# A change to a kernel

A Trainium2 kernel in raw Bass. Each change is traced through the code before it is run; then its result is given, and at the end why.

## The inputs

The reference program's inputs, by name, type and shape:

~~~text
L0_attn_x: float32 [1, 4096, 256]
L0_attn_rms_w: float32 [256]
L0_attn_W_in: float32 [256, 1024]
L0_attn_conv_w: float32 [512, 1, 4]
L0_attn_conv_b: float32 [512]
L0_attn_W_x: float32 [512, 544]
L0_attn_W_dt: float32 [512, 512]
L0_attn_A_log: float32 [512, 16]
L0_attn_W_out: float32 [512, 256]
L0_ffn_w1: float32 [8, 256, 704]
L0_ffn_w3: float32 [8, 256, 704]
L0_ffn_w2: float32 [8, 704, 256]
~~~

## The kernel

This version passes the check below.

~~~python
import concourse.bass as bass
from concourse import mybir
from contextlib import ExitStack
f32 = mybir.dt.float32
bf16 = mybir.dt.bfloat16
ALU = mybir.AluOpType
ACT = mybir.ActivationFunctionType
def mamba_moe_layer(nc, x, rms_w, W_in, conv_w, conv_b, W_x, W_dt, A_log, W_out, w1, w3, w2, out):
    T, D = x.shape[1], x.shape[2]
    DI, N = A_log.shape
    TAPS = conv_w.shape[2]
    E, _, FF = w1.shape
    P = 128
    TC = T // E
    NT = TC // P
    KD = D // P
    ND = DI // P
    HALO = TAPS - 1
    NG = 2
    GPD = N // NG
    Q = ND * GPD
    NS = Q * NG
    RING = 4
    SUMS = 4
    LAG = 4
    OWN = (9, 12, 20)
    SG = 4
    FT = FF // P
    FR = FF - FT * P
    W = 2 * N
    assert FR * 2 == P and Q % RING == 0 and Q % SUMS == 0 and TC == 512 and 3 * W <= P
    EPS = 1e-5
    ctx = ExitStack()
    with ctx:
        def sb(name, shape, dt=f32):
            return ctx.enter_context(nc.sbuf_tensor(name, shape, dt))
        def pb(name):
            return ctx.enter_context(nc.psum_tensor(name, [P, TC], f32))
        def sem(name):
            return ctx.enter_context(nc.semaphore(name))
        b_all = sb("b_all", [P, N, TC])
        c_all = sb("c_all", [P, N, TC])
        ring = sb("ring", [P, RING, NG, TC])
        sums = sb("sums", [P, SUMS, TC])
        dt_ = sb("dt_", [P, ND, TC])
        xs = sb("xs", [P, ND, TC])
        u_kept = sb("u_kept", [P, ND - 2, TC])
        sres_n = sb("sres_n", [P, ND, TC])
        sres = sb("sres", [P, ND, TC])
        xin = sb("xin", [P, NT, D])
        xT = sb("xT", [P, KD, TC])
        xpre = sb("xpre", [P, ND, HALO + TC])
        hb = sb("hb", [P, FT + 1, TC])
        x1 = sb("x1", [P, NT, D])
        xn2 = sb("xn2", [P, NT, D])
        bc_s = sb("bc_s", [3 * W, TC], bf16)
        win = sb("win", [P, KD, 2 * DI])
        wc = sb("wc", [P, ND, DI])
        wbc = sb("wbc", [P, ND, 3, W])
        wout = sb("wout", [P, ND, D])
        cdiag = sb("cdiag", [P, ND, TAPS - 1, P])
        w13 = sb("w13", [P, KD, 2, FT * P])
        w13t = sb("w13t", [P, KD, P])
        w2s = sb("w2s", [P, FT + 1, D])
        ident = sb("ident", [P, P])
        pick = sb("pick", [3 * W, W], bf16)
        a_neg = sb("a_neg", [P, ND, N])
        cw = sb("cw", [P, ND, TAPS])
        cb = sb("cb", [P, ND])
        rw = sb("rw", [P, KD])
        state = sb("state", [P, Q, NG])
        bn = sb("bn", [P, NT, 6])
        mv = sb("mv", [P, NT, 2])
        bn2 = sb("bn2", [P, NT, 6])
        mv2 = sb("mv2", [P, NT, 2])
        st = sb("st", [P, 11, NT])
        kept = sb("kept", [P, 2, 2, NT])
        st2 = sb("st2", [P, 4, NT])
        consts = sb("consts", [P, 6, NT])
        taken = sb("taken", [1, 1])
        bc_r = xn2[0:3 * W, 0:NT // 2, :].rearrange("p b d -> p (b d)")
        up_t = xn2[:, NT // 2:NT, :].rearrange("p b d -> p (b d)")
        wx_ld = hb[:, :, :].rearrange("p a b -> p (a b)")[:, 0:ND * (DI + W)].rearrange("p (k n) -> p k n", k=ND)
        wxT = ring[:, :, :, :].rearrange("p r g t -> p (r g) t")[:, 0:ND, :]
        wdt_ld = ring[:, :, :, :].rearrange("p r g t -> p (r g) t")[:, ND:2 * ND, :]
        ubank = pb("ubank")
        ybank = pb("ybank")
        ebank = [pb("ebank0"), pb("ebank1")]
        gbank = [pb(f"gbank{b}") for b in range(4)]
        NB = len(gbank)
        def spread_uses(*ss):
            return [("SP", SG * s + k) for s in ss for k in range(SG)]
        def uses(name, *ks):
            return [(name, k) for k in ks]
        USES = (uses("XT", *range(KD)) + spread_uses(4) + uses("IN", 0, 1) + spread_uses(5, 6) + uses("IN", 2, 3)
                + uses("M", 0) + spread_uses(7) + uses("M", 1) + uses("CV", 0) + uses("RES", 0) + uses("CV", 1) + uses("RES", 1, 2)
                + uses("CV", 2) + uses("RES", 3) + uses("CV", 3) + uses("OXT", *range(KD)) + uses("GATE", 0, 1, 2, 3, 4)
                + uses("TAIL", 0) + uses("BC", 0) + uses("UP", 0) + uses("DT", 0) + uses("UP", 1, 2) + uses("DT", 1)
                + uses("UP", 3, 4) + uses("DT", 2) + uses("DOWN", 0, 1) + uses("DT", 3) + spread_uses(0, 2, 1, 3))
        SPREADS = [(0, 0), (0, 1), (1, 0), (1, 1), (0, 2), (0, 3), (1, 2), (1, 3)]
        assert len(USES) % NB == 0
        PER = len(USES) // NB
        POS = {use: p for p, use in enumerate(USES)}
        OF_BACK = ("M", "OXT", "GATE", "TAIL", "UP", "DOWN")
        full = [sem(f"full{b}") for b in range(NB)]
        free = [sem(f"free{b}") for b in range(NB)]
        def known(i):
            return isinstance(i, int)
        def has_front(i):
            return not known(i) or i < E - 1
        def has_scan(i):
            return not known(i) or 0 <= i < E
        def has_back(i):
            return not known(i) or i >= 1
        def has_next(i):
            return not known(i) or i < E - 2
        def of_scan(use):
            return use[0] == "SP" and use[1] >= N
        def there(use, i):
            return has_scan(i) if of_scan(use) else has_back(i) if use[0] in OF_BACK else has_front(i)
        def uses_of(b, i, before=len(USES)):
            return sum(there(USES[p], i) for p in range(b, before, NB))
        lacking = [2 * PER - uses_of(b, -1) - uses_of(b, 0) for b in range(NB)]
        def nth(i, name, k):
            p = POS[name, k]
            b = p % NB
            if known(i):
                return b, lacking[b] + sum(uses_of(b, j) for j in range(-1, i)) + uses_of(b, i, p) + 1
            return b, (i + 1) * PER + p // NB + 1
        def wait_full(e, i, name, k):
            b, n = nth(i, name, k)
            e.wait_ge(full[b], n)
            return gbank[b]
        def wait_read(e, i, name, k):
            b, n = nth(i, name, k)
            e.wait_ge(free[b], n)
        def wait_free(e, i, name, k):
            b, n = nth(i, name, k)
            e.wait_ge(free[b], n - 1)
            return gbank[b]
        def wait_spread(e, c, which, n):
            k = SPREADS.index((which, n // SG)) * SG + n % SG
            wait_read(e, c if k >= N else c - 1, "SP", k)
        def filled(ins, name, k):
            ins.then_inc(full[POS[name, k] % NB], 1)
        def read_out(ins, name, k):
            ins.then_inc(free[POS[name, k] % NB], 1)
        events = []
        class Event:
            def __init__(self, name, number):
                self.sem, self.number = sem("s_" + name), number
                events.append(self)
            def wait(self, e, c, j=None):
                n = (c + 1) * self.number + (self.number if j is None else j)
                if not known(n) or n > self.number:
                    e.wait_ge(self.sem, n)
            def by(self, ins):
                ins.then_inc(self.sem, 1)
        x_in, x1_in, w13_in, w2_in, stored = (Event(n, k) for n, k in (
            ("x_in", 16), ("x1_in", 16), ("w13_in", 64), ("w2_in", 32), ("stored", 16)))
        bn_ok = Event("bn_ok", 1)
        stats = Event("stats", 1)
        scales = Event("scales", 11)
        kept_ok = Event("kept_ok", 2)
        xn_ok = Event("xn_ok", NT)
        halo_ok = Event("halo_ok", 1)
        xs_ok = Event("xs_ok", ND + 1)
        soft = Event("soft", 3 * ND)
        dt_ok = Event("dt_ok", ND)
        bc_ok = Event("bc_ok", 4)
        u_ok = Event("u_ok", ND)
        uk_ok = Event("uk_ok", ND - 2)
        sr_ok = Event("sr_ok", 1)
        bu_ok = Event("bu_ok", Q)
        e_ok = Event("e_ok", NS)
        h_ok = Event("h_ok", NS)
        st_ok = Event("st_ok", Q)
        ch_ok = Event("ch_ok", 2 * (Q - len(OWN)))
        cho_ok = Event("cho_ok", 2 * len(OWN))
        y_ok = Event("y_ok", Q)
        yg_ok = Event("yg_ok", ND)
        x1a_ok = Event("x1a_ok", NT)
        bn2_ok = Event("bn2_ok", 1)
        stats2 = Event("stats2", 1)
        scales2 = Event("scales2", 4)
        xn2_ok = Event("xn2_ok", NT)
        silu_ok = Event("silu_ok", 3)
        tail_ok = Event("tail_ok", 1)
        def wait_ch(e, c, q):
            own = sum(o <= q for o in OWN)
            if q in OWN:
                cho_ok.wait(e, c, 2 * own)
            else:
                ch_ok.wait(e, c, 2 * (q + 1 - own))
        s_ld = [sem(f"s_ld{n}") for n in range(4)]
        s_id = sem("s_id")
        s_c = sem("s_c")
        s_ca = sem("s_ca")
        s_tr = sem("s_tr")
        s_tc = sem("s_tc")
        POOL_CONSTS, DVE_CONSTS = 17, KD + ND * (TAPS - 1) + 3
        block = ctx.enter_context(nc.Block())
        def rows(t, c):
            return t[0, bass.ds(c * TC, TC), :].rearrange("(b p) d -> p b d", p=P)
        def run(e, table, group=None, before=None, always=False):
            def iteration(i):
                on = {"next": (has_next(i), i + 2), "handed": (not known(i) or i < E, i + 1), "front": (has_front(i), i + 1),
                      "scan": (has_scan(i), i), "back": (has_back(i), i - 1)}
                if has_scan(i) and before:
                    before(i)
                for q in range(Q):
                    if group and (always or has_scan(i)):
                        group(i, q)
                    for at, part, job in table:
                        if at == q and on[part][0]:
                            job(on[part][1], i)
            for _, part, job in table:
                if part == "next":
                    job(0, -2)
            iteration(-1)
            iteration(0)
            with e.Fori(1, E - 2) as i:
                iteration(i)
            for i in range(E - 2, E + 1):
                iteration(i)
        @block.sync
        def _(e):
            for ev in events:
                e.sem_inc(ev.sem, ev.number)
            for b in range(NB):
                e.sem_inc(full[b], lacking[b])
                e.sem_inc(free[b], lacking[b])
            def load_x(c):
                e.dma_start(xin[:, :, :], rows(x, c)).then_inc(x_in.sem, 16)
            def load_x1(c):
                e.dma_start(x1[:, :, :], rows(x, c)).then_inc(x1_in.sem, 16)
            def load_w13(c):
                for j, w in enumerate((w1, w3)):
                    src = w[bass.ds(c, 1), :, :].rearrange("a (k p) f -> p (a k) f", p=P)
                    e.dma_start(w13[:, :, j, :], src[:, :, 0:FT * P]).then_inc(w13_in.sem, 16)
                    e.dma_start(w13t[:, :, j * FR:(j + 1) * FR], src[:, :, FT * P:FF]).then_inc(w13_in.sem, 16)
            def load_w2(c):
                e.dma_start(w2s[:, 0:FT, :], w2[bass.ds(c, 1), 0:FT * P, :].rearrange("a (k p) d -> p (a k) d", p=P)).then_inc(w2_in.sem, 16)
                e.dma_start(w2s[P - FR:P, FT:FT + 1, :], w2[bass.ds(c, 1), FT * P:FF, :].rearrange("a p d -> p a d")).then_inc(w2_in.sem, 16)
            load_x(0)
            e.dma_start(cw[:, :, :], conv_w.rearrange("(d p) a k -> p d (a k)", p=P)).then_inc(s_ld[0], 16)
            e.dma_start(cb[:, :], conv_b.rearrange("(d p) -> p d", p=P), allow_slow_non_contiguous=True).then_inc(s_ld[0], 16)
            e.dma_start(rw[:, :], rms_w.rearrange("(d p) -> p d", p=P), allow_slow_non_contiguous=True).then_inc(s_ld[0], 16)
            e.dma_start(a_neg[:, :, :], A_log.rearrange("(d p) n -> p d n", p=P)).then_inc(s_ld[0], 16)
            e.dma_start(wx_ld, W_x.rearrange("(k p) n -> p k n", p=P)).then_inc(s_ld[1], 16)
            e.dma_start(win[:, :, :], W_in.rearrange("(k p) n -> p k n", p=P)).then_inc(s_ld[3], 16)
            e.dma_start(wdt_ld, W_dt.rearrange("(k p) n -> p k n", p=P)).then_inc(s_ld[2], 16)
            e.dma_start(wout[:, :, :], W_out.rearrange("(k p) n -> p k n", p=P)).then_inc(s_ld[3], 16)
            load_x1(0)
            load_w13(0)
            load_w2(0)
            def next_x(i):
                xs_ok.wait(e, i + 1, ND)
                load_x(i + 2)
            def back(i):
                if not known(i) or i < E:
                    wait_full(e, i, "UP", FT - 1)
                    load_w13(i)
                    wait_full(e, i, "DOWN", NT // 2 - 1)
                    load_w2(i)
                wait_read(e, i, "DOWN", NT // 2 - 1)
                e.dma_start(rows(out, i - 1), x1[:, :, :]).then_inc(stored.sem, 16)
                stored.wait(e, i - 1)
                if not known(i) or i < E:
                    load_x1(i)
            next_x(-1)
            next_x(0)
            with e.Fori(1, E - 2) as i:
                next_x(i)
                back(i)
            for i in range(E - 2, E + 1):
                back(i)
        @block.gpsimd
        def _(e):
            made = [0]
            def step(ins):
                made[0] += 1
                ins.then_inc(s_id, 1)
                e.wait_ge(s_id, made[0])
            step(e.memset(ident[:, :], 0.0))
            step(e.affine_select(out=ident[:, :], in_=ident[:, :], compare_op=ALU.not_equal, fill=1.0,
                                 base=0, pattern=[[-1, P]], channel_multiplier=1))
            for n, value in enumerate((-0.5, EPS, -1.0, 1.0, 0.0, 0.0)):
                step(e.memset(consts[:, n, :], value))
            step(e.memset(pick[:, :], 0.0))
            step(e.memset(state[:, :, :], 0.0))
            step(e.memset(xpre[:, :, 0:HALO], 0.0))
            step(e.memset(st[:, :, :], 0.0))
            step(e.memset(kept[:, :, :, :], 0.0))
            for r in range(3):
                step(e.affine_select(out=pick[:, :], in_=pick[:, :], compare_op=ALU.not_equal, fill=1.0,
                                     base=-r * W, pattern=[[-1, W]], channel_multiplier=1))
            step(e.memset(taken[:, :], 0.0))
            assert made[0] == POOL_CONSTS
            mhalf, eps, minus, one, zero = (consts[:, n, :] for n in range(5))
            zeros = consts[:, 4:6, :]
            def hand_on(c, i):
                if not known(c) or c < E:
                    scales.wait(e, c)
                x1a_ok.wait(e, c - 2)
                kept_ok.by(e.tensor_tensor(kept[:, 1, :, :], kept[:, 0, :, :], zeros, ALU.add))
                kept_ok.wait(e, c, 1)
                if not known(c) or c < E:
                    kept_ok.by(e.tensor_tensor(kept[:, 0, :, :], st[:, 9:11, :], zeros, ALU.add))
            def front(c, i):
                j = [0]
                def then(ins):
                    j[0] += 1
                    scales.by(ins)
                    scales.wait(e, c, j[0])
                m, v = mv[:, :, 0], mv[:, :, 1]
                ve, r, vr, ms, mse, r2, s, nm, bs, br, rp = (st[:, n, :] for n in range(11))
                stats.wait(e, c)
                xn_ok.wait(e, c - 1)
                kept_ok.wait(e, c - 1)
                then(e.tensor_tensor(ve, v, eps, ALU.add))
                then(e.tensor_tensor(r, ve, mhalf, ALU.pow))
                then(e.tensor_tensor(vr, v, r, ALU.mult))
                then(e.tensor_tensor(ms, vr, r, ALU.mult))
                then(e.tensor_tensor(mse, ms, eps, ALU.add))
                then(e.tensor_tensor(r2, mse, mhalf, ALU.pow))
                then(e.tensor_tensor(s, r, r2, ALU.mult))
                then(e.tensor_tensor(nm, m, minus, ALU.mult))
                then(e.tensor_tensor(bs, nm, s, ALU.mult))
                then(e.tensor_tensor(br, nm, r, ALU.mult))
                then(e.tensor_tensor(rp, r, one, ALU.add))
            def group(c, q):
                if q in OWN:
                    return
                slot, n = ring[:, q % RING, :, :], q % GPD * NG
                st_ok.wait(e, c, q + 1)
                if q < GPD:
                    for k in range(n, n + NG):
                        wait_spread(e, c, 1, k)
                ch_ok.by(e.tensor_tensor(slot, slot, c_all[:, n:n + NG, :], ALU.mult))
                ch_ok.wait(e, c, 2 * (q - sum(o < q for o in OWN)) + 1)
                y_ok.wait(e, c, q - SUMS + 1)
                ch_ok.by(e.tensor_tensor(sums[:, q % SUMS, :], slot[:, 0, :], slot[:, 1, :], ALU.add))
            def back(c, i):
                def then(ins, j):
                    scales2.by(ins)
                    scales2.wait(e, c, j)
                stats2.wait(e, c)
                xn2_ok.wait(e, c - 1)
                then(e.tensor_tensor(st2[:, 0, :], mv2[:, :, 1], eps, ALU.add), 1)
                then(e.tensor_tensor(st2[:, 1, :], st2[:, 0, :], mhalf, ALU.pow), 2)
                then(e.tensor_tensor(st2[:, 2, :], mv2[:, :, 0], minus, ALU.mult), 3)
                then(e.tensor_tensor(st2[:, 3, :], st2[:, 2, :], st2[:, 1, :], ALU.mult), 4)
            table = [(9, "back", back), (24, "handed", hand_on), (24, "next", front)]
            run(e, table, group)
        @block.vector
        def _(e):
            e.wait_ge(s_ld[1], 16)
            for r in range(3):
                e.tensor_copy(wbc[:, :, r, :], wx_ld[:, :, DI:DI + W]).then_inc(s_c, 1)
            for j in range(ND):
                e.wait_ge(s_tr, j + 1)
                e.tensor_copy(wxT[:, j, :], gbank[j][:, :]).then_inc(s_tc, 1)
            e.wait_ge(s_ld[0], 64)
            e.wait_ge(s_ld[3], 32)
            for k in range(KD):
                e.tensor_scalar(win[:, k, :], win[:, k, :], rw[:, k:k + 1], None, ALU.mult).then_inc(s_c, 1)
            e.wait_ge(s_id, POOL_CONSTS)
            for d in range(ND):
                for k in range(TAPS - 1):
                    e.tensor_scalar(cdiag[:, d, k, :], ident[:, :], cw[:, d, k:k + 1], None, ALU.mult).then_inc(s_c, 1)
            for k in range(ND):
                e.wait_ge(s_tr, ND + k + 1)
                e.tensor_copy(wc[:, k, :], gbank[k][:, :]).then_inc(s_tc, 1)
            def take():
                e.tensor_copy(taken[:, :], rw[0:1, 0:1])
            def row_stats(c, src, tmp, dst, first, second):
                for b in range(NT):
                    last = e.bn_stats(tmp[:, b, :], src[:, b, :])
                first.by(last)
                first.wait(e, c)
                take()
                for b in range(NT):
                    last = e.bn_aggr(dst[:, b, :], tmp[:, b, :])
                second.by(last)
            def x_stats(c, i):
                x_in.wait(e, c)
                stats.wait(e, c - 1)
                scales.wait(e, c - 1)
                row_stats(c, xin, bn, mv, bn_ok, stats)
            def split_bc(c, i):
                bank = wait_full(e, i, "BC", 0)
                bc_ok.wait(e, c - 1)
                bc_ok.by(e.tensor_copy(bc_s[:, :], bank[0:3 * W, :]))
                bc_ok.wait(e, c, 1)
                read_out(e.tensor_tensor(bc_r, bank[0:3 * W, :], bc_s[:, :], ALU.subtract), "BC", 0)
                wait_read(e, i, "BC", 0)
                for r in (1, 2):
                    bc_ok.by(e.tensor_copy(bc_s[r * W:(r + 1) * W, :], bc_r[r * W:(r + 1) * W, :]))
                bc_ok.wait(e, c, 3)
                third = slice(2 * W, 3 * W)
                bc_ok.by(e.tensor_tensor(bc_s[third, :], bc_r[third, :], bc_s[third, :], ALU.subtract))
            def dt_of(d):
                def job(c, i):
                    soft.wait(e, c, 3 * (d + 1))
                    dt_ok.by(e.scalar_tensor_tensor(dt_[:, d, :], xpre[:, d, HALO:HALO + TC], 0.0, dt_[:, d, :], ALU.max, ALU.add))
                return job
            def convolved(d):
                def job(c, i):
                    if d < 2:
                        u_ok.wait(e, c - 1, d + 1)
                    else:
                        uk_ok.wait(e, c - 1, d - 1)
                    bank = wait_full(e, i, "CV", d)
                    read_out(e.scalar_tensor_tensor(xs[:, d, :], xpre[:, d, HALO:HALO + TC], cw[:, d, HALO:TAPS], bank[:, :], ALU.mult, ALU.add),
                             "CV", d)
                return job
            def keep_u(c, i):
                dt_ok.wait(e, c)
                u_ok.wait(e, c - 1)
                for d in range(2, ND):
                    uk_ok.by(e.tensor_tensor(u_kept[:, d - 2, :], dt_[:, d, :], xs[:, d, :], ALU.mult))
            def u_of(c, d):
                bu_ok.wait(e, c, d * GPD)
                if d < 2:
                    dt_ok.wait(e, c, d + 1)
                    xs_ok.wait(e, c, ND)
                    u_ok.by(e.tensor_tensor(ubank[:, :], dt_[:, d, :], xs[:, d, :], ALU.mult))
                else:
                    uk_ok.wait(e, c, d - 1)
                    u_ok.by(e.tensor_copy(ubank[:, :], u_kept[:, d - 2, :]))
            def bu(c, q):
                n = q % GPD * NG
                u_ok.wait(e, c, q // GPD + 1)
                wait_ch(e, *((c, q - RING) if q >= RING else (c - 1, q - RING + Q)))
                if q < GPD:
                    for k in range(n, n + NG):
                        wait_spread(e, c, 0, k)
                bu_ok.by(e.tensor_tensor(ring[:, q % RING, :, :], b_all[:, n:n + NG, :],
                                         ubank[:, :].unsqueeze(1).broadcast_to([P, NG, TC]), ALU.mult))
            def start(c):
                u_of(c, 0)
                bu(c, 0)
            def group(c, q):
                bu_ok.wait(e, c, q + 1)
                st_ok.wait(e, c - 1, q + 1)
                for n in range(NG):
                    j = q * NG + n
                    e_ok.wait(e, c, j + 1)
                    row = ring[:, q % RING, n, :]
                    h_ok.by(e.tensor_tensor_scan(row, ebank[j % 2][:, :], row, initial=state[:, q, n:n + 1],
                                                 op0=ALU.mult, op1=ALU.add))
                if q + 1 < Q:
                    if (q + 1) % GPD == 0:
                        u_of(c, (q + 1) // GPD)
                    bu(c, q + 1)
                h_ok.wait(e, c, NG * (q + 1))
                st_ok.by(e.tensor_copy(state[:, q, :], ring[:, q % RING, :, TC - 1]))
                if q in OWN:
                    slot, n = ring[:, q % RING, :, :], q % GPD * NG
                    if q == OWN[0]:
                        wait_read(e, c, "SP", 2 * N - 1)
                    st_ok.wait(e, c, q + 1)
                    cho_ok.by(e.tensor_tensor(slot, slot, c_all[:, n:n + NG, :], ALU.mult))
                    cho_ok.wait(e, c, 2 * OWN.index(q) + 1)
                    y_ok.wait(e, c, q - SUMS + 1)
                    cho_ok.by(e.tensor_tensor(sums[:, q % SUMS, :], slot[:, 0, :], slot[:, 1, :], ALU.add))
            def gated(d):
                def job(c, i):
                    y_ok.wait(e, c, GPD * (d + 1))
                    sr_ok.wait(e, c)
                    yg_ok.by(e.tensor_tensor(sres[:, d, :], ybank[:, :], sres[:, d, :], ALU.mult))
                return job
            def add_rows(name, t, ready):
                def job(c, i):
                    bank = wait_full(e, i, name, t)
                    ready.wait(e, c)
                    two = x1[:, 2 * t:2 * t + 2, :]
                    read_out(e.tensor_tensor(two, two, bank[:, :].rearrange("p (b d) -> p b d", b=2), ALU.add), name, t)
                return job
            def x1_stats(c, i):
                for t in range(NT // 2):
                    wait_read(e, i, "M", t)
                stats2.wait(e, c - 1)
                scales2.wait(e, c - 1)
                row_stats(c, x1, bn2, mv2, bn2_ok, stats2)
            def hidden(f):
                def job(c, i):
                    silu_ok.wait(e, c, 2)
                    bank = wait_full(e, i, "UP", f)
                    read_out(e.tensor_tensor(hb[:, f, :], hb[:, f, :], bank[:, :], ALU.mult), "UP", f)
                return job
            def hidden_tail(c, i):
                silu_ok.wait(e, c, 3)
                wait_read(e, i, "TAIL", 0)
                tail_ok.by(e.tensor_tensor(hb[FR:P, FT, :], hb[FR:P, FT, :], up_t[FR:P, :], ALU.mult))
            table = [(LAG - 1, "back", gated(ND - 1)), (4, "scan", dt_of(ND - 1)), (5, "scan", keep_u),
                     (6, "back", add_rows("M", 0, x1a_ok)), (7, "back", add_rows("M", 1, x1a_ok)), (8, "back", x1_stats),
                     (8, "front", convolved(0)), (10, "front", convolved(1)), (12, "front", convolved(2)), (13, "front", convolved(3)),
                     (18, "front", split_bc), (20, "back", hidden_tail), (20, "back", hidden(0)), (21, "front", dt_of(0)),
                     (21, "back", hidden(1)), (21, "back", hidden(2)), (22, "next", x_stats), (23, "front", dt_of(1)),
                     (23, "back", hidden(3)), (23, "back", hidden(4)), (25, "front", dt_of(2)),
                     (26, "back", add_rows("DOWN", 0, xn2_ok)), (28, "back", add_rows("DOWN", 1, xn2_ok))]
            table += [(GPD * (d + 1) + LAG - 1, "scan", gated(d)) for d in range(ND - 1)]
            run(e, table, group, before=start)
        @block.scalar
        def _(e):
            LOG_EXP = "natural_log_exp_and_others"
            e.preload_act_table_set(LOG_EXP)
            e.wait_ge(s_ld[0], 64)
            e.activation(a_neg[:, :, :], a_neg[:, :, :], ACT.Exp).then_inc(s_ca, 1)
            e.wait_ge(s_ca, 1)
            e.activation(a_neg[:, :, :], a_neg[:, :, :], ACT.Copy, scale=-1.0).then_inc(s_ca, 1)
            e.wait_ge(s_ca, 2)
            e.wait_ge(s_c, DVE_CONSTS)
            e.wait_ge(s_id, POOL_CONSTS)
            def group(c, q):
                d = q // GPD
                dt_ok.wait(e, c, d + 1)
                for n in range(NG):
                    j = q * NG + n
                    h_ok.wait(e, c, j - 1)
                    k = q % GPD * NG + n
                    e_ok.by(e.activation(ebank[j % 2][:, :], dt_[:, d, :], ACT.Exp, scale=a_neg[:, d, k:k + 1]))
            def move(name, k, i, dst, bias=None):
                bank = wait_full(e, i, name, k)
                if bias is None:
                    ins = e.activation(dst, bank[:, :], ACT.Copy)
                else:
                    ins = e.activation(dst, bank[:, :], ACT.Identity, bias=bias)
                read_out(ins, name, k)
            def normal(c, i):
                scales.wait(e, c)
                for b in range(NT):
                    xn_ok.by(e.activation(xin[:, b, :], xin[:, b, :], ACT.Identity,
                                          bias=st[:, 8, b:b + 1], scale=st[:, 6, b:b + 1]))
            def turned(name):
                def job(c, i):
                    for k in range(KD):
                        move(name, k, i, xT[:, k, :])
                return job
            def before_conv(*ds):
                def job(c, i):
                    for d in ds:
                        dt_ok.wait(e, c - 1, d + 1)
                        move("IN", d, i, xpre[:, d, HALO:HALO + TC])
                return job
            def res(*ds):
                def job(c, i):
                    sr_ok.wait(e, c - 1)
                    for d in ds:
                        move("RES", d, i, sres_n[:, d, :])
                return job
            def front_silus(c, i):
                wait_read(e, i, "CV", ND - 1)
                halo_ok.by(e.activation(xpre[:, :, 0:HALO], xpre[:, :, TC:TC + HALO], ACT.Copy))
                e.preload_act_table(ACT.Silu)
                halo_ok.wait(e, c)
                for d in range(ND):
                    xs_ok.by(e.activation(xs[:, d, :], xs[:, d, :], ACT.Silu, bias=cb[:, d:d + 1]))
                xs_ok.by(e.activation(sres_n[:, :, :], sres_n[:, :, :], ACT.Silu))
                e.preload_act_table_set(LOG_EXP)
            def dt_raw(d):
                return lambda c, i: move("DT", d, i, xpre[:, d, HALO:HALO + TC])
            def softplus(d):
                def job(c, i):
                    e_ok.wait(e, c - 1, GPD * NG * (d + 1))
                    if d < 2:
                        u_ok.wait(e, c - 1, d + 1)
                    else:
                        uk_ok.wait(e, c - 1, d - 1)
                    if d < ND - 1:
                        wait_read(e, i, "DT", d)
                    else:
                        wait_read(e, i - 1, "SP", N - 1)
                    soft.by(e.activation(dt_[:, d, :], xpre[:, d, HALO:HALO + TC], ACT.Abs))
                    soft.wait(e, c, 3 * d + 1)
                    soft.by(e.activation(dt_[:, d, :], dt_[:, d, :], ACT.Exp, scale=-1.0))
                    soft.wait(e, c, 3 * d + 2)
                    soft.by(e.activation(dt_[:, d, :], dt_[:, d, :], ACT.Ln, bias=1.0))
                return job
            def spread(s):
                which, g = SPREADS[s]
                def job(c, i):
                    used = Q - GPD + (g + 1) * SG // NG
                    if which == 0:
                        bu_ok.wait(e, c - 1, used)
                    else:
                        wait_ch(e, c - 1, used - 1)
                    for k in range(SG):
                        move("SP", SG * s + k, i, (b_all, c_all)[which][:, SG * g + k, :])
                return job
            def res_on(c, i):
                xs_ok.wait(e, c)
                if has_back(i):
                    wait_full(e, i, "M", NT // 2 - 1)
                sr_ok.by(e.activation(sres[:, :, :], sres_n[:, :, :], ACT.Copy))
            def residual(c, i):
                x1_in.wait(e, c)
                kept_ok.wait(e, c + 1, 1)
                for b in range(NT):
                    x1a_ok.by(e.activation(x1[:, b, :], x1[:, b, :], ACT.Identity,
                                           bias=kept[:, 1, 0, b:b + 1], scale=kept[:, 1, 1, b:b + 1]))
            def normal2(c, i):
                scales2.wait(e, c)
                for b in range(NT):
                    xn2_ok.by(e.activation(xn2[:, b, :], x1[:, b, :], ACT.Identity,
                                           bias=st2[:, 3, b:b + 1], scale=st2[:, 1, b:b + 1]))
            def gate(*fs):
                def job(c, i):
                    for f in fs:
                        move("GATE", f, i, hb[:, f, :])
                return job
            def tails(c, i):
                bank = wait_full(e, i, "TAIL", 0)
                silu_ok.by(e.activation(hb[FR:P, FT, :], bank[0:FR, :], ACT.Copy))
                read_out(e.activation(up_t[FR:P, :], bank[FR:P, :], ACT.Copy), "TAIL", 0)
            def gate_silus(c, i):
                e.preload_act_table(ACT.Silu)
                wait_read(e, i, "TAIL", 0)
                silu_ok.by(e.activation(hb[:, 0:FT, :], hb[:, 0:FT, :], ACT.Silu))
                silu_ok.by(e.activation(hb[FR:P, FT, :], hb[FR:P, FT, :], ACT.Silu))
                e.preload_act_table_set(LOG_EXP)
            table = [(1, "front", turned("XT")), (1, "scan", spread(4)), (2, "front", before_conv(0)), (2, "scan", softplus(ND - 1)),
                     (3, "front", before_conv(1)), (3, "scan", spread(5)), (4, "scan", spread(6)),
                     (5, "front", before_conv(2)), (5, "back", residual), (6, "front", before_conv(3)), (7, "scan", spread(7)),
                     (8, "scan", res_on), (9, "front", res(0)), (11, "back", normal2), (11, "front", res(1, 2)),
                     (13, "front", res(3)), (14, "back", turned("OXT")), (14, "front", front_silus), (15, "back", gate(0, 1)),
                     (16, "back", gate(2, 3)), (17, "back", gate(4)), (17, "back", tails), (18, "back", gate_silus),
                     (20, "front", dt_raw(0)), (20, "front", softplus(0)), (22, "front", dt_raw(1)), (22, "front", softplus(1)),
                     (24, "front", dt_raw(2)), (24, "front", softplus(2)), (26, "next", normal), (28, "front", dt_raw(3)),
                     (29, "front", spread(0)), (30, "front", spread(2)), (31, "front", spread(1)), (31, "front", spread(3))]
            run(e, table, group)
        @block.tensor
        def _(e):
            def product(out_ap, terms):
                for n, (a, b) in enumerate(terms):
                    last = e.matmul(out_ap, a, b, start=(n == 0), stop=(n == len(terms) - 1))
                return last
            def cols(n):
                return slice(n * P, (n + 1) * P)
            e.wait_ge(s_id, POOL_CONSTS)
            e.wait_ge(s_ld[1], 16)
            for j in range(ND):
                for k in range(ND):
                    last = e.transpose(gbank[j][:, cols(k)], wx_ld[:, k, cols(j)], ident[:, :])
                last.then_inc(s_tr, 1)
            e.wait_ge(s_ld[2], 16)
            e.wait_ge(s_tc, ND)
            for k in range(ND):
                product(gbank[k][:, :], [(wxT[:, j, cols(k)], wdt_ld[:, j, :]) for j in range(ND)]).then_inc(s_tr, 1)
            e.wait_ge(s_tc, 2 * ND)
            e.wait_ge(s_c, DVE_CONSTS)
            e.wait_ge(s_ca, 2)
            def group(i, q):
                c, q = (i, q - LAG) if q >= LAG else (i - 1, q - LAG + Q)
                if not has_scan(c):
                    return
                if q % GPD == 0:
                    yg_ok.wait(e, c, q // GPD)
                wait_ch(e, c, q)
                y_ok.by(e.matmul(ybank[:, :], ident[:, :], sums[:, q % SUMS, :],
                                 start=(q % GPD == 0), stop=(q % GPD == GPD - 1)))
            def turn(name, src, done):
                def job(c, i):
                    done.wait(e, c)
                    for k in range(KD):
                        bank = wait_free(e, i, name, k)
                        for b in range(NT):
                            last = e.transpose(bank[:, cols(b)], src[:, b, cols(k)], ident[:, :])
                        filled(last, name, k)
                return job
            def project_in(name, *ds):
                def job(c, i):
                    if (name, ds[0]) == ("IN", 0):
                        for k in range(KD):
                            wait_read(e, i, "XT", k)
                    for d in ds:
                        m = d + (ND if name == "RES" else 0)
                        bank = wait_free(e, i, name, d)
                        filled(product(bank[:, :], [(win[:, k, cols(m)], xT[:, k, :]) for k in range(KD)]), name, d)
                return job
            def convolve(d):
                def job(c, i):
                    if POS["IN", d] % NB != POS["CV", d] % NB:
                        wait_read(e, i, "IN", d)
                    bank = wait_free(e, i, "CV", d)
                    filled(product(bank[:, :], [(cdiag[:, d, k, :], xpre[:, d, k:k + TC]) for k in range(TAPS - 1)]), "CV", d)
                return job
            def bc(c, i):
                xs_ok.wait(e, c, ND)
                bank = wait_free(e, i, "BC", 0)
                filled(product(bank[0:3 * W, :], [(wbc[:, k, :, :].rearrange("p r n -> p (r n)"), xs[:, k, :]) for k in range(ND)]), "BC", 0)
            def dt_in(d):
                def job(c, i):
                    bank = wait_free(e, i, "DT", d)
                    filled(product(bank[:, :], [(wc[:, k, cols(d)], xs[:, k, :]) for k in range(ND)]), "DT", d)
                return job
            def spread(s):
                which, g = SPREADS[s]
                def job(c, i):
                    bc_ok.wait(e, c)
                    for k in range(SG):
                        n = which * N + SG * g + k
                        bank = wait_free(e, i, "SP", SG * s + k)
                        filled(e.matmul(bank[:, :], pick[:, n:n + 1].broadcast_to([3 * W, P]), bc_s[:, :], start=True, stop=True),
                               "SP", SG * s + k)
                return job
            def project(t):
                def job(c, i):
                    yg_ok.wait(e, c)
                    bank = wait_free(e, i, "M", t)
                    for b in range(2):
                        last = product(bank[:, b * D:(b + 1) * D], [(sres[:, k, cols(2 * t + b)], wout[:, k, :]) for k in range(ND)])
                    filled(last, "M", t)
                return job
            def expand(name, *fs):
                def job(c, i):
                    if (name, fs[0]) == ("GATE", 0):
                        w13_in.wait(e, c)
                        for k in range(KD):
                            wait_read(e, i, "OXT", k)
                    for f in fs:
                        bank = wait_free(e, i, name, f)
                        filled(product(bank[:, :], [(w13[:, k, int(name == "UP"), cols(f)], xT[:, k, :]) for k in range(KD)]), name, f)
                return job
            def tail(c, i):
                bank = wait_free(e, i, "TAIL", 0)
                filled(product(bank[:, :], [(w13t[:, k, :], xT[:, k, :]) for k in range(KD)]), "TAIL", 0)
            def contract(t):
                def job(c, i):
                    w2_in.wait(e, c)
                    tail_ok.wait(e, c)
                    if t == 0:
                        wait_read(e, i, "UP", FT - 1)
                    bank = wait_free(e, i, "DOWN", t)
                    for b in range(2):
                        tok = cols(2 * t + b)
                        last = product(bank[:, b * D:(b + 1) * D], [(hb[:, f, tok], w2s[:, f, :]) for f in range(FT)]
                                       + [(hb[FR:P, FT, tok], w2s[FR:P, FT, :])])
                    filled(last, "DOWN", t)
                return job
            table = [(0, "front", turn("XT", xin, xn_ok)), (0, "scan", spread(4)),
                     (1, "front", project_in("IN", 0, 1)), (2, "scan", spread(5)), (3, "scan", spread(6)),
                     (3, "front", project_in("IN", 2)), (4, "front", project_in("IN", 3)), (5, "back", project(0)),
                     (6, "scan", spread(7)), (6, "back", project(1)), (7, "front", convolve(0)),
                     (8, "front", project_in("RES", 0)), (9, "front", convolve(1)), (10, "front", project_in("RES", 1, 2)),
                     (11, "front", convolve(2)), (12, "front", project_in("RES", 3)), (12, "front", convolve(3)),
                     (13, "back", turn("OXT", xn2, xn2_ok)), (14, "back", expand("GATE", 0, 1)), (15, "back", expand("GATE", 2, 3)),
                     (16, "back", expand("GATE", 4)), (16, "back", tail), (17, "front", bc), (18, "back", expand("UP", 0)),
                     (19, "front", dt_in(0)), (20, "back", expand("UP", 1, 2)), (21, "front", dt_in(1)),
                     (22, "back", expand("UP", 3, 4)), (23, "front", dt_in(2)), (24, "back", contract(0)),
                     (26, "back", contract(1)), (27, "front", dt_in(3)), (28, "front", spread(0)), (29, "front", spread(2)),
                     (30, "front", spread(1)), (31, "front", spread(3))]
            run(e, table, group, always=True)
_INS = ["L0_attn_x", "L0_attn_rms_w", "L0_attn_W_in", "L0_attn_conv_w", "L0_attn_conv_b", "L0_attn_W_x", "L0_attn_W_dt",
        "L0_attn_A_log", "L0_attn_W_out", "L0_ffn_w1", "L0_ffn_w3", "L0_ffn_w2"]
def kernel(**inputs):
    import numpy as _np
    import concourse.bacc as _bacc
    from concourse import mybir as _mybir
    from concourse.bass_utils import run_bass_kernel_spmd as _run
    nc = _bacc.Bacc("TRN2", target_bir_lowering=False, num_devices=1)
    arrays, args = {}, []
    for name in _INS:
        a = _np.ascontiguousarray(inputs[name])
        arrays[f"in_{name}_dram"] = a
        args.append(nc.dram_tensor(f"in_{name}_dram", a.shape, _mybir.dt.from_np(a.dtype), kind="ExternalInput").ap())
    shape = inputs["L0_attn_x"].shape
    args.append(nc.dram_tensor("out_dram", shape, f32, kind="ExternalOutput").ap())
    mamba_moe_layer(nc, *args)
    r = _run(nc, [arrays], core_ids=[0])
    return r.results[0]["out_dram"]
~~~

## The check

Each version is built for the chip and then run in the instruction-level simulator with its race detector on. The run must end, and the outputs must be finite and agree with the reference within bounds. A version can fail by a data race, a semaphore race, a deadlock, NaN or inf, wrong values, a read of memory that it has not written, or a refusal by the build. The simulator fills memory that was never written with NaN and refuses most reads of bytes that still belong to an earlier tile.

## Change 1, to the kernel above

~~~diff
--- before.py
+++ after.py
@@ -192,20 +192,21 @@
                 cho_ok.wait(e, c, 2 * own)
             else:
                 ch_ok.wait(e, c, 2 * (q + 1 - own))
-        s_ld = [sem(f"s_ld{n}") for n in range(4)]
+        s_ld = [sem(f"s_ld{n}") for n in range(5)]
         s_id = sem("s_id")
         s_c = sem("s_c")
         s_ca = sem("s_ca")
         s_tr = sem("s_tr")
         s_tc = sem("s_tc")
-        POOL_CONSTS, DVE_CONSTS = 17, KD + ND * (TAPS - 1) + 3
+        POOL_CONSTS, DVE_CONSTS = 17, KD + ND * (TAPS - 1)
+        spare = (ubank, ybank, *ebank)
         block = ctx.enter_context(nc.Block())
         def rows(t, c):
             return t[0, bass.ds(c * TC, TC), :].rearrange("(b p) d -> p b d", p=P)
         def run(e, table, group=None, before=None, always=False):
             def iteration(i):
                 on = {"next": (has_next(i), i + 2), "handed": (not known(i) or i < E, i + 1), "front": (has_front(i), i + 1),
-                      "scan": (has_scan(i), i), "back": (has_back(i), i - 1)}
+                      "set-up": (known(i) and i == -1, 0), "scan": (has_scan(i), i), "back": (has_back(i), i - 1)}
                 if has_scan(i) and before:
                     before(i)
                 for q in range(Q):
@@ -247,10 +248,10 @@
             e.dma_start(cb[:, :], conv_b.rearrange("(d p) -> p d", p=P), allow_slow_non_contiguous=True).then_inc(s_ld[0], 16)
             e.dma_start(rw[:, :], rms_w.rearrange("(d p) -> p d", p=P), allow_slow_non_contiguous=True).then_inc(s_ld[0], 16)
             e.dma_start(a_neg[:, :, :], A_log.rearrange("(d p) n -> p d n", p=P)).then_inc(s_ld[0], 16)
+            e.dma_start(win[:, :, :], W_in.rearrange("(k p) n -> p k n", p=P)).then_inc(s_ld[3], 16)
             e.dma_start(wx_ld, W_x.rearrange("(k p) n -> p k n", p=P)).then_inc(s_ld[1], 16)
-            e.dma_start(win[:, :, :], W_in.rearrange("(k p) n -> p k n", p=P)).then_inc(s_ld[3], 16)
             e.dma_start(wdt_ld, W_dt.rearrange("(k p) n -> p k n", p=P)).then_inc(s_ld[2], 16)
-            e.dma_start(wout[:, :, :], W_out.rearrange("(k p) n -> p k n", p=P)).then_inc(s_ld[3], 16)
+            e.dma_start(wout[:, :, :], W_out.rearrange("(k p) n -> p k n", p=P)).then_inc(s_ld[4], 16)
             load_x1(0)
             load_w13(0)
             load_w2(0)
@@ -351,29 +352,30 @@
                 then(e.tensor_tensor(st2[:, 1, :], st2[:, 0, :], mhalf, ALU.pow), 2)
                 then(e.tensor_tensor(st2[:, 2, :], mv2[:, :, 0], minus, ALU.mult), 3)
                 then(e.tensor_tensor(st2[:, 3, :], st2[:, 2, :], st2[:, 1, :], ALU.mult), 4)
-            table = [(9, "back", back), (24, "handed", hand_on), (24, "next", front)]
+            table = [(9, "back", back), (21, "handed", hand_on), (21, "next", front)]
             run(e, table, group)
         @block.vector
         def _(e):
-            e.wait_ge(s_ld[1], 16)
-            for r in range(3):
-                e.tensor_copy(wbc[:, :, r, :], wx_ld[:, :, DI:DI + W]).then_inc(s_c, 1)
-            for j in range(ND):
-                e.wait_ge(s_tr, j + 1)
-                e.tensor_copy(wxT[:, j, :], gbank[j][:, :]).then_inc(s_tc, 1)
-            e.wait_ge(s_ld[0], 64)
-            e.wait_ge(s_ld[3], 32)
-            for k in range(KD):
-                e.tensor_scalar(win[:, k, :], win[:, k, :], rw[:, k:k + 1], None, ALU.mult).then_inc(s_c, 1)
-            e.wait_ge(s_id, POOL_CONSTS)
-            for d in range(ND):
-                for k in range(TAPS - 1):
-                    e.tensor_scalar(cdiag[:, d, k, :], ident[:, :], cw[:, d, k:k + 1], None, ALU.mult).then_inc(s_c, 1)
-            for k in range(ND):
-                e.wait_ge(s_tr, ND + k + 1)
-                e.tensor_copy(wc[:, k, :], gbank[k][:, :]).then_inc(s_tc, 1)
+            def scale_weights():
+                e.wait_ge(s_ld[0], 64)
+                e.wait_ge(s_ld[3], 16)
+                for k in range(KD):
+                    e.tensor_scalar(win[:, k, :], win[:, k, :], rw[:, k:k + 1], None, ALU.mult).then_inc(s_c, 1)
+                for d in range(ND):
+                    for k in range(TAPS - 1):
+                        e.tensor_scalar(cdiag[:, d, k, :], ident[:, :], cw[:, d, k:k + 1], None, ALU.mult).then_inc(s_c, 1)
+            def weights_x(c, i):
+                e.wait_ge(s_ld[1], 16)
+                for r in range(3):
+                    e.tensor_copy(wbc[:, :, r, :], wx_ld[:, :, DI:DI + W]).then_inc(s_tc, 1)
+                for j in range(ND):
+                    e.wait_ge(s_tr, j + 1)
+                    e.tensor_copy(wxT[:, j, :], spare[j][:, :]).then_inc(s_tc, 1)
+                for k in range(ND):
+                    e.wait_ge(s_tr, ND + k + 1)
+                    e.tensor_copy(wc[:, k, :], spare[k][:, :]).then_inc(s_tc, 1)
             def take():
-                e.tensor_copy(taken[:, :], rw[0:1, 0:1])
+                e.tensor_copy(taken[:, :], ident[0:1, 0:1])
             def row_stats(c, src, tmp, dst, first, second):
                 for b in range(NT):
                     last = e.bn_stats(tmp[:, b, :], src[:, b, :])
@@ -494,11 +496,12 @@
                 silu_ok.wait(e, c, 3)
                 wait_read(e, i, "TAIL", 0)
                 tail_ok.by(e.tensor_tensor(hb[FR:P, FT, :], hb[FR:P, FT, :], up_t[FR:P, :], ALU.mult))
-            table = [(LAG - 1, "back", gated(ND - 1)), (4, "scan", dt_of(ND - 1)), (5, "scan", keep_u),
+            e.wait_ge(s_id, POOL_CONSTS)
+            table = [(0, "set-up", lambda c, i: scale_weights()), (14, "set-up", weights_x), (LAG - 1, "back", gated(ND - 1)), (4, "scan", dt_of(ND - 1)), (5, "scan", keep_u),
                      (6, "back", add_rows("M", 0, x1a_ok)), (7, "back", add_rows("M", 1, x1a_ok)), (8, "back", x1_stats),
                      (8, "front", convolved(0)), (10, "front", convolved(1)), (12, "front", convolved(2)), (13, "front", convolved(3)),
                      (18, "front", split_bc), (20, "back", hidden_tail), (20, "back", hidden(0)), (21, "front", dt_of(0)),
-                     (21, "back", hidden(1)), (21, "back", hidden(2)), (22, "next", x_stats), (23, "front", dt_of(1)),
+                     (21, "back", hidden(1)), (21, "back", hidden(2)), (19, "next", x_stats), (23, "front", dt_of(1)),
                      (23, "back", hidden(3)), (23, "back", hidden(4)), (25, "front", dt_of(2)),
                      (26, "back", add_rows("DOWN", 0, xn2_ok)), (28, "back", add_rows("DOWN", 1, xn2_ok))]
             table += [(GPD * (d + 1) + LAG - 1, "scan", gated(d)) for d in range(ND - 1)]
@@ -512,7 +515,6 @@
             e.wait_ge(s_ca, 1)
             e.activation(a_neg[:, :, :], a_neg[:, :, :], ACT.Copy, scale=-1.0).then_inc(s_ca, 1)
             e.wait_ge(s_ca, 2)
-            e.wait_ge(s_c, DVE_CONSTS)
             e.wait_ge(s_id, POOL_CONSTS)
             def group(c, q):
                 d = q // GPD
@@ -640,18 +642,19 @@
             def cols(n):
                 return slice(n * P, (n + 1) * P)
             e.wait_ge(s_id, POOL_CONSTS)
-            e.wait_ge(s_ld[1], 16)
-            for j in range(ND):
+            e.wait_ge(s_c, DVE_CONSTS)
+            def weights_x(c, i):
+                e.wait_ge(s_ld[1], 16)
+                for j in range(ND):
+                    for k in range(ND):
+                        last = e.transpose(spare[j][:, cols(k)], wx_ld[:, k, cols(j)], ident[:, :])
+                    last.then_inc(s_tr, 1)
+                e.wait_ge(s_ld[2], 16)
+                e.wait_ge(s_tc, 3 + ND)
                 for k in range(ND):
-                    last = e.transpose(gbank[j][:, cols(k)], wx_ld[:, k, cols(j)], ident[:, :])
-                last.then_inc(s_tr, 1)
-            e.wait_ge(s_ld[2], 16)
-            e.wait_ge(s_tc, ND)
-            for k in range(ND):
-                product(gbank[k][:, :], [(wxT[:, j, cols(k)], wdt_ld[:, j, :]) for j in range(ND)]).then_inc(s_tr, 1)
-            e.wait_ge(s_tc, 2 * ND)
-            e.wait_ge(s_c, DVE_CONSTS)
-            e.wait_ge(s_ca, 2)
+                    product(spare[k][:, :], [(wxT[:, j, cols(k)], wdt_ld[:, j, :]) for j in range(ND)]).then_inc(s_tr, 1)
+                e.wait_ge(s_tc, 3 + 2 * ND)
+                e.wait_ge(s_ld[4], 16)
             def group(i, q):
                 c, q = (i, q - LAG) if q >= LAG else (i - 1, q - LAG + Q)
                 if not has_scan(c):
@@ -740,7 +743,7 @@
                                        + [(hb[FR:P, FT, tok], w2s[FR:P, FT, :])])
                     filled(last, "DOWN", t)
                 return job
-            table = [(0, "front", turn("XT", xin, xn_ok)), (0, "scan", spread(4)),
+            table = [(12, "set-up", weights_x), (0, "front", turn("XT", xin, xn_ok)), (0, "scan", spread(4)),
                      (1, "front", project_in("IN", 0, 1)), (2, "scan", spread(5)), (3, "scan", spread(6)),
                      (3, "front", project_in("IN", 2)), (4, "front", project_in("IN", 3)), (5, "back", project(0)),
                      (6, "scan", spread(7)), (6, "back", project(1)), (7, "front", convolve(0)),
~~~

### Trace

1. The diff, hunk by hunk.
- `s_ld` grows to five semaphores. `DVE_CONSTS` loses 3. `spare` names ubank, ybank, ebank0 and ebank1. `on` gains "set-up", live only at i == -1.
- Sync: the `win` DMA moves ahead of `wx_ld`, and `wout` counts on `s_ld[4]`.
- Pool: hand_on and front move from 24 to 21.
- Vector: the preamble splits into `scale_weights` (set-up, q 0) and `weights_x` (set-up, q 14). wbc copies count on `s_tc`, `take` reads `ident`, and x_stats moves from 22 to 19.
- Scalar: the wait on `s_c` goes.
- Tensor: the preamble waits on `s_c`, its transposes and products move into `weights_x` (set-up, q 12), and the wait on `s_ca` goes.

2. Shapes. SPREADS uses g up to 3 with SG = 4, so N = 16, W = 32, GPD = 8. `spare` has four banks and USES has IN 0..3, so ND = 4 and Q = 32. A bank row holds `2 * D` in 512 columns, so D = 256 and KD = 2. Every table position 0..31 exists.

3. Does `DVE_CONSTS` still count what is incremented? `scale_weights` does KD increments plus ND*(TAPS-1) on `s_c`, exactly the new constant. The three wbc copies now land on `s_tc`, whose waits became 3 + ND = 7 and 3 + 2*ND = 11. The counts agree.

4. Loads. `e.wait_ge(s_ld[3], 16)` is now met by the `win` DMA alone, since `wout` has its own `s_ld[4]`. One DMA per semaphore means 16 signifies that all of it landed; the DMA page of the Trainium skill says a lower value does not show which bytes have landed. `cw` and `rw` are covered by `s_ld[0]` at 64, four DMAs. That closes.

5. Vector start. Before `run`, `e.wait_ge(s_id, POOL_CONSTS)` precedes everything, so `take` reads a written `ident`. `run` first calls "next" jobs with (0, -2), so x_stats(0) runs: x_in wait is 32, the initial 16 plus the DMA's 16; `stats` and `scales` waits for c = -1 are skipped since n is not above the number. Then iteration -1 at q = 0 runs `scale_weights`, releasing Tensor's `s_c` wait. Scalar reads neither win nor cdiag, so dropping its wait on `s_c` exposes nothing there.

6. Is Tensor's lost wait on `s_ca` a hole? It guarded `a_neg`, which only Scalar reads, and Scalar keeps `e.wait_ge(s_ca, 2)`. No hole.

7. Memory held across the move. `wx_ld` lies in hb, `wxT` and `wdt_ld` in ring. In iteration -1 only "front", "next", "handed" and "set-up" jobs run (group is skipped on Vector since has_scan(-1) is false), and none of the front jobs before q = 14 touches hb or ring. ubank, ybank and ebank are likewise idle. Nothing overlaps.

8. Order on Tensor in iteration -1. `group` returns at once for i = -1: c is -2 or -1, has_scan false. The table jobs then run by q, and among equal q in list order, from `for at, part, job in table: if at == q`. Up to q = 11: XT, IN 0..3, CV 0, RES 0, CV 1, RES 1 and 2, CV 2. At q = 12 the list holds `(12, "set-up", weights_x)` as its first element, ahead of `(12, "front", project_in("RES", 3))` and `(12, "front", convolve(3))`. So `weights_x` comes first, then RES 3, then CV 3.

9. Order on Vector in iteration -1: q 0 scale_weights, q 8 convolved(0), q 10 convolved(1), q 12 convolved(2), q 13 convolved(3), q 14 weights_x.

10. Can the two `weights_x` meet? Tensor's waits for `s_ld[1]`, makes the transposes with `s_tr` reaching 4, waits for `s_ld[2]`, then executes `e.wait_ge(s_tc, 3 + ND)`, that is 7. The only increments of `s_tc` are in Vector's `weights_x`, at q 14. `s_tc` is 0 until then.

11. Vector must first pass convolved(3) at q 13. It calls `wait_full(e, i, "CV", 3)`. Count the position of CV 3 in USES: XT 0-1, SP4 2-5, IN 6-7, SP5/6 8-15, IN 16-17, M0 18, SP7 19-22, M1 23, CV0 24, RES0 25, CV1 26, RES1/2 27-28, CV2 29, RES3 30, CV3 31. Bank 31 % 4 = 3. At i = -1 the earlier uses in bank 3 that are there are IN 1 (7) and RES 1 (27); positions 3, 11, 15, 19 are scan spreads and 23 is M 1, all absent. The wait is for full[3] at lacking[3] + 3.

12. Who supplies it? full[3] starts at lacking[3]; IN 1 and RES 1 take it to lacking[3] + 2. The third increment is `filled(..., "CV", d)` in convolve(3), which stands behind Tensor's blocked `weights_x` in the same program. Could another fill of bank 3 stand in? All `filled` calls are on Tensor, and none comes before that point.

13. So Tensor waits for `s_tc` 7, which needs Vector past convolved(3); Vector waits for full[3], which needs Tensor past `weights_x`. Neither wait depends on timing. The others follow: Scalar stops on RES 3 at its q 13, Sync in next_x(-1) on xs_ok, and Pool in front(1) on stats(1).

14. Remaining places, briefly. Pool's move to 21 keeps hand_on before front in the list, so front's `kept_ok.wait(e, c - 1)` can be met, and that wait orders front's rewrite of st[:, 9:11] after hand_on's read. Vector's x_stats at 19 and the steady loop are never reached. Before the stop, the Tensor transposes write only the idle `spare` banks, with fp32 in and out and `ident` ready, so no earlier race appears; nothing in the new operands is illegal for its engine.

15. Weighed: the cycle between `e.wait_ge(s_tc, 3 + ND)` and `wait_full(e, i, "CV", 3)` is met on every schedule, in the first iteration, before any output is stored. The forecast is that the run hangs there.

Verdict before the run: it deadlocks (chance of passing: 3 in 100).

### Result

The version deadlocked.

~~~text
DeadlockException: Deadlock detected!
simulate(): machine quiescent with 64 timeline(s) still parked — deadlock:
  core 0 I-110: parked on SemWait { wait: SyncWait { sync_type: semaphore, id: 119, ant_name: Some("s_xs_ok"), wait_mode: sem_ge_imm, wait_value: Some(9), wait_reg: None }, receive_overhead_ns: 0 }
  core 0 I-1306: parked on SemWait { wait: SyncWait { sync_type: semaphore, id: 103, ant_name: Some("full3"), wait_mode: sem_ge_imm, wait_value: Some(17), wait_reg: None }, receive_overhead_ns: 7 }
  core 0 I-284: parked on SemWait { wait: SyncWait { sync_type: semaphore, id: 114, ant_name: Some("s_stats"), wait_mode: sem_ge_imm, wait_value: Some(3), wait_reg: None }, receive_overhead_ns: 8 }
[cut]
~~~

## Trying a fix

Steps 10 to 13 already found this fault. `full3` at 17 is step 11's `lacking[3] + 3`, with `lacking[3]` 14. `s_xs_ok` at 9 is Sync's 5 + ND, and `s_stats` at 3 is Pool's `front(1)`. The rest of the message is cut. Tensor's `weights_x` must follow `convolve(3)`.

~~~diff
--- before.py
+++ after.py
@@ -744,5 +744,5 @@
                     filled(last, "DOWN", t)
                 return job
-            table = [(12, "set-up", weights_x), (0, "front", turn("XT", xin, xn_ok)), (0, "scan", spread(4)),
+            table = [(13, "set-up", weights_x), (0, "front", turn("XT", xin, xn_ok)), (0, "scan", spread(4)),
                      (1, "front", project_in("IN", 0, 1)), (2, "scan", spread(5)), (3, "scan", spread(6)),
                      (3, "front", project_in("IN", 2)), (4, "front", project_in("IN", 3)), (5, "back", project(0)),
~~~

At position 13 Tensor has issued `convolve(3)`, so Vector passes `convolved(3)` and meets it in `weights_x`. Both finish before `bc` at 17 reads `wbc` and before `dt_in(0)` at 19 reads `wc`. No count changes. The waits on `s_tr` and `s_tc` order the reuse of `ring` and, inside `weights_x`, of the spare banks. The risk is a fault in the earlier statistics or the later reuse that the hang hid; recounting Pool at 21 against Vector at 19 shows none. Chance of passing: 90 in 100.

The patched version passed the check.

The run confirms the cure, though not on a chip: Tensor and Vector now meet in `weights_x`, and no fault that the hang hid shows in the check. No wait or count is added, and the change's regrouping stays; Tensor only issues RES 3 and `convolve(3)` ahead of the set-up products. By the code, Vector's set-up entry at 13 instead of 14 would serve too, since it is listed before `convolved(3)`.

## Why change 1 failed

`run` issues jobs of equal position in list order, and an engine blocked in one job issues nothing behind it. A handshake must therefore not stand before a fill on one engine and after the wait for that fill on the other. In the kernel before the change, both halves ran in the preamble, ahead of any wait on `full` or `free`. The rule comes from the code; the Trainium skill's architecture page adds that each engine runs its own instruction stream and synchronizes only through semaphores, so a chip would hang too (not run).

The trace in hindsight. The forecast before the first run was right, and by the real cause: steps 8 to 13 decided it and hold. Scalar's stop on RES 3 and Tensor's `s_tc` wait lie outside the printed excerpt. The trace named no second fault, and the patched version showed none. It passes with the regrouped loads of step 4 and the dropped `s_ca` wait of step 6 still in it, which agrees with those two steps, though no run tested either alone.

To carry over. When set-up work moves into per-engine job tables, compare the relative order of the shared jobs on each pair of engines, list order at equal positions included: if one engine waits, ahead of a signal that it gives (here a fill), for something that another engine supplies only after its own wait for that signal, directly or through further engines, the program deadlocks.
